# A change to a kernel

A Trainium2 kernel in raw Bass. Each change is traced through the code before it is run; then its result is given, and at the end why.

## The inputs

The reference program's inputs, by name, type and shape:

~~~text
x: float32 [4, 256, 128]
ctx_768: float32 [4, 512, 96]
g_xattn: float32 [2]
g_ffn: float32 [2]
L0_xattn_Wq: float32 [128, 128]
L0_xattn_bq: float32 [128]
L0_xattn_Wk: float32 [96, 128]
L0_xattn_bk: float32 [128]
L0_xattn_Wv: float32 [96, 128]
L0_xattn_bv: float32 [128]
L0_ffn_w_gate: float32 [352, 128]
L0_ffn_w_up: float32 [352, 128]
L0_ffn_w_down: float32 [128, 352]
L1_xattn_Wq: float32 [128, 128]
L1_xattn_bq: float32 [128]
L1_xattn_Wk: float32 [96, 128]
L1_xattn_bk: float32 [128]
L1_xattn_Wv: float32 [96, 128]
L1_xattn_bv: float32 [128]
L1_xattn_W1: float32 [128, 256]
L1_xattn_b1: float32 [256]
L1_xattn_W2: float32 [256, 128]
L1_xattn_b2: float32 [128]
L1_ffn_Wr: float32 [128, 8]
L1_ffn_W1: float32 [8, 128, 512]
L1_ffn_b1: float32 [8, 512]
L1_ffn_W2: float32 [8, 512, 128]
L1_ffn_b2: float32 [8, 128]
~~~

## The kernel

This version passes the check below. Parts that the changes do not touch are left out, as marked.

~~~python
from contextlib import ExitStack
import concourse.bass as bass
from concourse import mybir
ALU = mybir.AluOpType
ACT = mybir.ActivationFunctionType
AX_X = mybir.AxisListType.X
F32 = mybir.dt.float32
BF16 = mybir.dt.bfloat16
I32 = mybir.dt.int32
U32 = mybir.dt.uint32
P = 128
B, LQ, D = 4, 256, 128
LK, DT = 512, 96
NT = LQ // P
NC = LK // P
H, DH = 16, 8
HG, NG = 4, 4
FI = 352
QB = 16
E, F = 8, 512
# ... lines 21 to 26 stand in the diff
K_PARTS = [0, 1, 2, 0, 1, 0]
STACK = len(Q_PARTS) * DH
FILL = 112
ROWS = FILL + 3
FIRST = FILL - STACK
PAY = 2 * D + 4
# ... lines 33 to 77 left out
        self.sem, self.names, self.made = sem, names, 0
# ... lines 79 to 116 left out
def flamingo_kernel(nc, a):
    out = a["out"]
    with ExitStack() as ctx:
        def sb(name, shape, dt=F32):
            return ctx.enter_context(nc.sbuf_tensor(name, shape, dt))
        def pb(name, shape, dt=F32):
            return ctx.enter_context(nc.psum_tensor(name, shape, dt))
        def sem(name):
            return ctx.enter_context(nc.semaphore(name))
# ... lines 126 to 129 left out
        ident = sb("ident", [P, P])
        identb = sb("identb", [P, P], BF16)
        ones = sb("ones", [P, P])
        onesb = sb("onesb", [P, P], BF16)
# ... lines 134 to 154 left out
        ff_b2 = sb("ff_b2", [P, D])
        ff_b2g = sb("ff_b2g", [P, D])
        NQW = 6 * D + FI
# ... lines 158 to 164 stand in the diff
        ctxT = sb("ctxT", [DT + 1, LK])
        k0T = sb("k0T", [P, LK])
        k1T = sb("k1T", [P, LK])
# ... lines 168 to 212 left out
        b_rows = ks[0:3, 0:E * (F + D)]
# ... lines 214 to 217 left out
        pT = sb("pT", [P, 2 * HG * NC * LQ])
# ... lines 219 to 228 left out
        b12, b12r = room(F + D)[0:E], room(F + D)[0:E]
# ... lines 230 to 258 left out
        skipped = sb("skipped", [P, TILES * E])
        t_exp = sb("t_exp", [P, TILES])
        t_off = sb("t_off", [P, TILES])
        t_used = sb("t_used", [P, TILES])
        t_row = sb("t_row", [P, TILES])
        t_row2 = sb("t_row2", [P, TILES])
        t_row3 = sb("t_row3", [P, TILES])
        exp_i = sb("exp_i", [P, 2 * TILES], I32)
        ids = sb("ids", [P, TILES], I32)
# ... lines 268 to 282 stand in the diff
        psD = pb("psD", [P, 512])
        psG = pb("psG", [P, 512])
        psX = pb("psX", [P, 512])
# ... lines 286 to 305 left out
        qw_loaded, ew_loaded, b12_loaded = sem("qw_loaded"), sem("ew_loaded"), sem("b12_loaded")
# ... lines 307 to 317 left out
                                                                       sem("bqs_ready"))
        plan_dve = sem("plan_dve")
        first_ids_loaded = [sem(f"ids_loaded{k}") for k in range(RING)]
# ... lines 321 to 328 stand in the diff
            m = ap.shape[1]
            return ap.rearrange("p (m o) -> p m o", o=1).broadcast_to([ap.shape[0], m, n])
        def stacked(x, g, w, first=0, last=ROWS):
            return x[first:last, g * HG * w:(g + 1) * HG * w]
        block = ctx.enter_context(nc.Block())
        def load_ctx(sp, b):
            sp.dma_start(r3(ctx_in[:, :], NC), a["ctx_768"][b].rearrange("(c p) d -> p c d", p=P)
                         ).then_inc(ctx_loaded, 16)
        def store_parts(sp, b, dram, parts, w, stored):
            n, o = len(Q_PARTS), 0
            for k in range(3):
                sp.dma_start(dram[(b * n + o) * P:(b * n + o + 3 - k) * P, :].rearrange("(s p) m -> p s m", p=P),
                             parts[k]).then_inc(stored, 16)
                o += 3 - k
        def load_parts(sp, b, dst, dram, g, w):
# ... lines 344 to 365 stand in the diff
                if len(src.shape) == 1:
                    src = src.rearrange("(a d) -> a d", a=1) if dst.shape[0] == 1 else src.rearrange("(d a) -> d a", a=1)
                sp.dma_start(dst, src).then_inc(loaded, 16)
            load_ctx(sp, 0)
            load(wk0[0:DT, :], a["L0_xattn_Wk"], wk_loaded)
            load(wk0[DT:DT + 1, :], a["L0_xattn_bk"], wk_loaded)
            load(bq[:, 0:1], a["L0_xattn_bq"], wq_loaded)
            load(wv0[0:DT, :], a["L0_xattn_Wv"], wv_loaded)
            load(wv0[DT:DT + 1, :], a["L0_xattn_bv"], wv_loaded)
            sp.wait_ge(pad_ready, 1)
# ... lines 376 to 391 left out
            sp.wait_ge(*ape.after(0, "ctxT"))
# ... lines 393 to 397 left out
            load(ff_w1[:, :], a["L1_xattn_W1"], w_loaded)
            load(ff_b1[:, 0:1], a["L1_xattn_b1"][0:P], w_loaded)
            load(ff_b1[:, 1:2], a["L1_xattn_b1"][P:2 * P], w_loaded)
            load(ff_w2[:, :, :], a["L1_xattn_W2"].rearrange("(c p) d -> p c d", p=P), w_loaded)
            load(ff_b2[:, :], a["L1_xattn_b2"].partition_broadcast(P), w_loaded)
            load(wr[:, :], a["L1_ffn_Wr"], w_loaded)
            sp.wait_ge(ones_done, 1)
            sp.wait_ge(stacks_cleared, 2)
# ... lines 406 to 412 stand in the diff
                if 0 < b < B - 1:
                    sp.wait_ge(*ape.after(b, "ctxT"))
                    load_ctx(sp, b + 1)
            def k1_store(b):
                sp.wait_ge(*k1_parts.after(b, "k1c"))
                p = r3(k1p[:, :], 3)
                store_parts(sp, b, k_parts, (p, p[:, 0:2, :], p[:, 0:1, :]), LK, kp_stored)
            def q1_store(b):
                sp.wait_ge(*q1_parts.after(b, "q1c"))
                p = r3(q1p[:, :], 3)
                store_parts(sp, b, q_parts, (p, p[:, 1:3, :], p[:, 2:3, :]), LQ, qp_stored)
            def load_group(g):
                def f(b):
                    if g == 0:
                        sp.wait_ge(kp_stored, 48 * (b + 1))
                    if b:
                        sp.wait_ge(*scoresT.after(b - 1, f"e{g}_7"))
                    load_parts(sp, b, ks, k_parts, g, LK)
                    if g == 0:
                        sp.wait_ge(qp_stored, 48 * (b + 1))
                    load_parts(sp, b, qs, q_parts, g, LQ)
                return f
            def n_move(g):
                def f(b):
                    sp.wait_ge(*copied.after(b, f"g{g}"))
# ... lines 438 to 440 left out
            def experts_in(b):
                if b == 0:
                    sp.wait_ge(bias_dve, 4)
                    for s, part in enumerate((b12a, b12b, b12c)):
                        sp.dma_start(b_rows[s:s + 1, :], part).then_inc(b_rows_loaded, 16)
            def dest(b):
                sp.wait_ge(*tdve.after(b, "gate"))
                sp.dma_start(row_dram[b * LQ:(b + 1) * LQ, :].rearrange("(t p) c -> p t c", t=NT),
                             r3(pay[:, :], NT)).then_inc(rows_stored, 16)
            shares = {"ctxT": ctxT, "k1_store": k1_store, "q1_store": q1_store, "up0": experts_in, "dest": dest}
            for g in range(NG):
# ... lines 452 to 458 stand in the diff
            return nc.tensor.matmul(o, l, r, start=start, stop=stop, **k)
        def mm4(o, l, r, start=True, stop=True):
# ... lines 461 to 464 left out
        def transposes(o, i, n, w=P):
            for c in range(n):
                last = nc.tensor.transpose(o[:, c * P:(c + 1) * P], i[:, c * w:(c + 1) * w], ident[:, :])
            return last
        def pe_steps(pe):
# ... lines 470 to 482 left out
            def _(b):
# ... lines 484 to 487 left out
                mm4(psD[:, :], wk0[:, :], ctxT[:, :]).then_inc(*ape.step(b, "k0"))
            @step("k1")
            def _(b):
# ... lines 491 to 493 left out
                mm4(psX[:, :], wk1[:, :], ctxT[:, :]).then_inc(*kv_pe.step(b, "k1"))
# ... lines 495 to 507 left out
            def _(b):
                pe.wait_ge(*aact.after(b, "k0"))
                pe.wait_ge(*aact.after(b, "a_ln1"))
                transposes(psD, ln_a, NT).then_inc(*ape.step(b, "aT"))
            @step("q0")
            def _(b):
# ... lines 514 to 516 left out
                mm4(psD[:, 0:LQ], wq0[:, :], lnT[:, :]).then_inc(*ape.step(b, "q0"))
            for t in range(NT):
                @step(f"s{t}")
                def _(b, t=t):
                    pe.wait_ge(*(aact.after(b, "q0") if t == 0 else adve.after(b, "x10")))
                    mm4(psD[:, :], q0T[:, t * P:(t + 1) * P], k0T[:, :]).then_inc(*ape.step(b, f"s{t}"))
                @step(f"pT{t}")
                def _(b, t=t):
                    pe.wait_ge(*aact.after(b, f"p{t}"))
                    transposes(psD, p0, NC).then_inc(*ape.step(b, f"pT{t}"))
                @step(f"pv{t}")
                def _(b, t=t):
                    if t == 0:
                        pe.wait_ge(*kv_act.after(b, "v0"))
                    pe.wait_ge(*aact.after(b, f"pT{t}"))
# ... lines 532 to 535 left out
            def _(b):
# ... lines 537 to 539 left out
                transposes(psA, w_add, 4).then_inc(set_pe, 1)
                transposes(psA[:, 512:1024], w_add[:, 512:1024], 2).then_inc(set_pe, 1)
# ... lines 542 to 547 left out
            def _(b):
# ... lines 549 to 551 left out
                transposes(psG, xq, NT).then_inc(*bpe.step(b, "xqT"))
            for t in range(NT):
                @step(f"gate{t}")
                def _(b, t=t):
# ... lines 556 to 558 left out
                    mm4(psG[:, 0:FI], xqT[:, t * P:(t + 1) * P], guT[:, 0:FI]).then_inc(*bpe.step(b, f"gate{t}"))
                @step(f"up{t}")
                def _(b, t=t):
                    pe.wait_ge(*bdve.after(b, f"u{t}"))
                    mm4(psG[:, 0:FI], xqT[:, t * P:(t + 1) * P], guT[:, FI:2 * FI]).then_inc(*bpe.step(b, f"up{t}"))
# ... lines 564 to 580 left out
            def _(b):
                pe.wait_ge(*bact.after(b, "c_ln1"))
                transposes(psG, ln_c, NT).then_inc(*bpe.step(b, "cT"))
            @step("q1")
            def _(b):
                pe.wait_ge(*bact.after(b, "cT"))
                mm4(psG[:, 0:LQ], wq1[:, :], ln_cT[:, :]).then_inc(*bpe.step(b, "q1"))
# ... lines 588 to 671 left out
            def _(b):
                pe.wait_ge(*tdve.after(b, "o1"))
                transposes(psX, o1, NT).then_inc(*tpe.step(b, "outT"))
# ... lines 675 to 703 left out
            def _(b):
                pe.wait_ge(*tdve.after(b, "lsub"))
                mm(psX[:, 0:E], below[:, :], onehot[:, 0:E])
                mm(psX[:, E:2 * E], below[:, :], onehot[:, E:2 * E], True, False)
                mm(psX[:, E:2 * E], onesb[:, :], onehot[:, 0:E], False, True)
                for half in range(2):
                    mm(psX[:, (2 + half) * E:(3 + half) * E], onesb[:, :], onehot[:, 0:E], True, False)
                    last = mm(psX[:, (2 + half) * E:(3 + half) * E], onesb[:, :], onehot[:, E:2 * E], False, True)
                last.then_inc(*tpe.step(b, "rank"))
            return s
# ... lines 714 to 752 stand in the diff
            s = pe_steps(pe)
            v1_step = s["v1"]
            def v1(b):
# ... lines 756 to 774 stand in the diff
                o = n * NT + t
                nc.scalar.activation(dst(t), src(t), ACT.Identity, bias=shift[:, o:o + 1],
                                     scale=rstd[:, o:o + 1]).then_inc(*steps.step(b, f"{p}_ln{t}"))
        def act_steps(act):
# ... lines 779 to 798 left out
            for name, dst in (("ctxT", ctxT[0:DT, :]), ("k0", k0T[:, :])):
                @step(name)
                def _(b, name=name, dst=dst):
# ... lines 802 to 804 left out
                    nc.scalar.copy(dst, psD[0:dst.shape[0], :]).then_inc(*aact.step(b, name))
            @step("v0")
            def _(b):
# ... lines 808 to 810 left out
                nc.scalar.copy(v0[:, :], psX[:, :]).then_inc(*kv_act.step(b, "v0"))
            @step("k1")
            def _(b):
# ... lines 814 to 817 left out
                nc.scalar.copy(k1T[:, :], psX[:, :]).then_inc(*kv_act.step(b, "k1"))
                nc.scalar.copy(k1p[:, 0:LK], psX[:, :]).then_inc(*kv_act.step(b, "k1a"))
# ... lines 820 to 828 left out
            def _(b):
                act.wait_ge(*kv_pe.after(b, "v1"))
                nc.scalar.copy(v_all[:, b * NC * D:(b + 1) * NC * D],
                               psX[:, :]).then_inc(*kv_act.step(b, "v1"))
            @step("aT")
            def _(b):
                act.wait_ge(*ape.after(b, "aT"))
                nc.scalar.copy(lnT[:, :], psD[:, 0:LQ]).then_inc(*aact.step(b, "aT"))
# ... lines 837 to 843 left out
            for t in range(NT):
# ... lines 845 to 851 left out
                def _(b, t=t):
                    act.wait_ge(*ape.after(b, f"pT{t}"))
                    nc.scalar.copy(p0T[:, :], psD[:, :]).then_inc(*aact.step(b, f"pT{t}"))
                @step(f"gate{t}")
                def _(b, t=t):
                    act.wait_ge(*bpe.after(b, f"gate{t}"))
                    nc.scalar.activation(th[:, :], psG[:, 0:FI], ACT.Tanh, scale=0.5).then_inc(*bact.step(b, f"th{t}"))
                @step(f"hqT{t}")
                def _(b, t=t):
                    act.wait_ge(*bpe.after(b, f"hqT{t}"))
                    nc.scalar.copy(hqT[:, 0:2 * P], psG[:, 0:2 * P])
                    nc.scalar.copy(hqT[0:FI - 2 * P, 2 * P:3 * P],
                                   psG[0:FI - 2 * P, 2 * P:3 * P]).then_inc(*bact.step(b, f"hqT{t}"))
            @step("w_turn")
            def _(b):
# ... lines 867 to 869 left out
                nc.scalar.copy(guT[:, 0:512], psA[:, 0:512]).then_inc(set_act, 1)
                act.wait_ge(set_pe, 2)
                nc.scalar.copy(guT[:, 512:2 * FI], psA[:, 512:2 * FI]).then_inc(set_act, 1)
                act.wait_ge(set_pe, 3)
                nc.scalar.copy(downT[:, 0:2 * D], psB[:, 0:2 * D])
                nc.scalar.copy(downT[0:FI - 2 * P, 2 * D:3 * D], psB[0:FI - 2 * P, 2 * D:3 * D]).then_inc(set_act, 1)
            @step("xqT")
            def _(b):
                act.wait_ge(*bpe.after(b, "xqT"))
                nc.scalar.copy(xqT[:, :], psG[:, 0:LQ]).then_inc(*bact.step(b, "xqT"))
            @step("cT")
            def _(b):
                act.wait_ge(*bpe.after(b, "cT"))
                nc.scalar.copy(ln_cT[:, :], psG[:, 0:LQ]).then_inc(*bact.step(b, "cT"))
# ... lines 884 to 894 left out
            for g in range(NG):
# ... lines 896 to 909 left out
                def _(b, g=g):
# ... lines 911 to 915 left out
                    nc.scalar.copy(ou[:, g * LQ:(g + 1) * LQ], psC[:, 0:LQ]).then_inc(*ou_ready.step(b, f"g{g}"))
            @step("outT")
            def _(b):
                act.wait_ge(*tpe.after(b, "outT"))
                nc.scalar.copy(oT[:, :], psX[:, 0:LQ]).then_inc(*tact.step(b, "outT"))
            @step("w1")
            def _(b):
                act.wait_ge(*tpe.after(b, "w1"))
                for c in range(2):
                    nc.scalar.activation(hT[:, c * LQ:(c + 1) * LQ], psX[:, c * LQ:(c + 1) * LQ], ACT.Relu,
                                         bias=ff_b1[:, c:c + 1]).then_inc(*tact.step(b, f"h{c}"))
            @step("dT")
            def _(b):
                act.wait_ge(*tpe.after(b, "dT"))
                nc.scalar.copy(dT[:, :], psX[:, 0:LQ]).then_inc(*tact.step(b, "dT"))
            @step("route")
            def _(b):
# ... lines 933 to 942 stand in the diff
                act.dma_start(dst, src).then_inc(loaded, 16)
            load(r3(x_in[:, 0:LQ], NT), a["x"][0].rearrange("(t p) d -> p t d", p=P), x_loaded)
            load(wq0[:, :], a["L0_xattn_Wq"], wq_loaded)
            s = act_steps(act)
            v0_step = s["v0"]
            def v0_and_constants(b):
# ... lines 949 to 952 left out
                if b == 0:
                    act.wait_ge(w1_loaded, 64)
                    for dst, src in ((wk1[:, :], wk1_in), (wq1[:, :], wq1_in), (bq1_row, bq1_in)):
                        nc.scalar.copy(dst.rearrange("p (d h) -> p d h", h=H),
# ... lines 957 to 969 stand in the diff
                nc.vector.bn_stats(stat[:, o:o + 6], src(t)).then_inc(*steps.step(b, f"{p}_stat{t}"))
            for t in range(NT):
# ... lines 972 to 974 left out
        def quant_shares(dve, s, names, steps, pool, p, src, n, o, before=None):
            ob, nb = o // QB, n // QB
            amax, scale, bump, inv = (x[:, ob:ob + nb] for x in (q_amax, q_scale, q_bump, q_inv))
            norm, exp, add = (x[:, o:o + n] for x in (q_norm, q_exp, q_add))
# ... lines 979 to 982 left out
            def inverse(b):
# ... lines 984 to 987 left out
                nc.vector.tensor_scalar(bump, scale, 1.0 + 2.0 ** -22, None,
                                        ALU.mult).then_inc(*steps.step(b, f"{p}_bump"))
# ... lines 990 to 995 left out
            def magic(b):
                dve.wait_ge(*steps.after(b, f"{p}_exp"))
                nc.vector.tensor_scalar(exp, exp, 1.0, 1.5 * 2.0 ** 22, ALU.max,
                                        ALU.mult).then_inc(*steps.step(b, f"{p}_magic"))
            def plus(b):
                dve.wait_ge(*steps.after(b, f"{p}_magic"))
                nc.vector.tensor_tensor(add, norm, exp, ALU.add).then_inc(*steps.step(b, f"{p}_add"))
            def minus(b):
                dve.wait_ge(*steps.after(b, f"{p}_add"))
                nc.vector.tensor_tensor(add, add, exp, ALU.subtract).then_inc(*steps.step(b, f"{p}_sub"))
            s.update(zip(names, (largest, inverse, exponent, magic, plus, minus)))
        def dve_steps(dve):
# ... lines 1008 to 1019 left out
            for t in range(NT):
# ... lines 1021 to 1026 left out
                def _(b, t=t):
# ... lines 1028 to 1032 left out
                    nc.vector.tensor_tensor(rt0[:, t:t + 1], rs0[:, t:t + 1], tg[:, 0:1],
                                            ALU.mult).then_inc(*adve.step(b, f"rt{t}"))
                    dve.wait_ge(*adve.after(b, f"rt{t}"))
                    dve.wait_ge(*ape.after(b, f"pv{t}"))
                    nc.vector.scalar_tensor_tensor(x1(b, t), psD[:, 0:D], rt0[:, t:t + 1], x(b, t),
                                                   ALU.mult, ALU.add).then_inc(*adve.step(b, f"x1{t}"))
                @step(f"gate{t}")
                def _(b, t=t):
                    dve.wait_ge(*bact.after(b, f"th{t}"))
                    nc.vector.scalar_tensor_tensor(u[:, :], th[:, :], 1.0, psG[:, 0:FI], ALU.add,
                                                   ALU.mult).then_inc(*bdve.step(b, f"u{t}"))
                @step(f"up{t}")
                def _(b, t=t):
                    dve.wait_ge(*bdve.after(b, f"u{t}"))
                    dve.wait_ge(*bpe.after(b, f"up{t}"))
                    nc.vector.scalar_tensor_tensor(hid[:, t * FI:(t + 1) * FI], u[:, :], 0.5, psG[:, 0:FI],
                                                   ALU.mult, ALU.mult).then_inc(*bdve.step(b, f"h{t}"))
                @step(f"down{t}")
                def _(b, t=t):
                    dve.wait_ge(*bpe.after(b, f"down{t}"))
                    nc.vector.scalar_tensor_tensor(x2[:, b * LQ + t * P:b * LQ + (t + 1) * P], psG[:, 0:D], tg[:, 2:3],
                                                   x1(b, t), ALU.mult, ALU.add).then_inc(*bdve.step(b, f"x2{t}"))
                @step(f"oT{t}")
                def _(b, t=t):
# ... lines 1057 to 1061 left out
                    nc.vector.tensor_tensor(r3(o1[:, t * D:(t + 1) * D], H), o[:, :, 0:DH],
                                            wide(orc[:, t * H:(t + 1) * H], DH), ALU.mult).then_inc(*tdve.step(b, f"o{t}"))
# ... lines 1064 to 1125 left out
            def _(b):
                if b:
                    return
                dve.wait_ge(b12_loaded, 32)
                nc.vector.tensor_copy(b12a, b12).then_inc(bias_dve, 1)
                dve.wait_ge(bias_dve, 1)
                nc.vector.tensor_tensor(b12r, b12, b12a, ALU.subtract).then_inc(bias_dve, 1)
# ... lines 1133 to 1137 left out
                nc.vector.tensor_scalar(ff_b2g[:, :], ff_b2[:, :], tg[:, 1:2], None, ALU.mult).then_inc(set_dve, 1)
            for g in range(NG):
# ... lines 1140 to 1149 left out
                def _(b, g=g):
# ... lines 1151 to 1153 left out
                    nc.vector.tensor_copy(nmT[:, g * LQ:(g + 1) * LQ],
                                          psC[:, :].bitcast(BF16)[0:3 * HG, 0:LQ]).then_inc(*copied.step(b, f"g{g}"))
# ... lines 1156 to 1172 left out
            def _(b):
                dve.wait_ge(*tpe.after(b, "logit"))
                nc.vector.tensor_reduce(lmx[:, :], lg, AX_X, ALU.max).then_inc(*tdve.step(b, "lmx"))
# ... lines 1176 to 1181 left out
            def _(b):
                if b == 0:
                    dve.wait_ge(consts, CONSTS)
                dve.wait_ge(*tdve.after(b, "leq"))
                nc.vector.tensor_tensor(lrank[:, :], leq[:, :], first_w[:, :],
                                        ALU.mult).then_inc(*tdve.step(b, "lrank"))
# ... lines 1188 to 1193 left out
            def _(b):
                dve.wait_ge(*tdve.after(b, "lfirst"))
                nc.vector.tensor_tensor(r3(onehot[:, :], NT), r3(lrank[:, :], NT), wide(lfirst[:, :], E),
                                        ALU.is_equal).then_inc(*tdve.step(b, "onehot"))
# ... lines 1198 to 1200 left out
            def _(b):
                dve.wait_ge(*tact.after(b, "lexp"))
                nc.vector.tensor_reduce(lsum[:, :], r3(lexp[:, :], NT), AX_X, ALU.add).then_inc(*tdve.step(b, "lsum"))
            @step("gate")
            def _(b):
                dve.wait_ge(*tdve.after(b, "lsum"))
                done(nc.vector.reciprocal(pmax[:, :], lsum[:, :]), b, "pmax")
                nc.vector.tensor_scalar(pv[:, :, 2 * D:2 * D + 1], pmax[:, :].rearrange("p (t o) -> p t o", o=1),
                                        tg[:, 3:4], None, ALU.mult).then_inc(*tdve.step(b, "gate"))
            @step("rank")
            def _(b):
                dve.wait_ge(*tpe.after(b, "rank"))
                done(nc.vector.tensor_tensor(pos[:, :], psX[:, 0:NT * E], count[:, :], ALU.add), b, "pos")
                done(nc.vector.tensor_tensor(pick[:, :], pos[:, :], onehot[:, :], ALU.mult), b, "pick")
                done(nc.vector.tensor_reduce(dest[:, :], r3(pick[:, :], NT), AX_X, ALU.add), b, "dest")
                if b:
                    dve.wait_ge(ids_scattered, 16 * NT * b)
                nc.vector.tensor_copy(desti[:, :], dest[:, :]).then_inc(*tdve.step(b, "desti"))
# ... lines 1219 to 1237 stand in the diff
            dve.memset(pay[:, :], 0.0)
            dve.memset(ones_rows[:, :], 1.0).then_inc(ones_done, 1)
            nc.vector.memset(ctxT[DT:DT + 1, :], 1.0).then_inc(v_pad, 1)
# ... lines 1241 to 1244 left out
            def constants(b):
                if b == 0:
# ... lines 1247 to 1249 left out
                    nc.vector.tensor_scalar(bqs[:, 0:1], bq[:, 0:1], float(D) ** -0.5, None,
                                            ALU.mult).then_inc(bqs_ready, 1)
            def b12(b):
                b12_step(b)
                if b == 0:
# ... lines 1255 to 1260 stand in the diff
            s["a_ln"], s["b12"] = constants, b12
            walk(s)
            pn = [0]
            def plan(i, wait=True):
                pn[0] += 1
                i.then_inc(plan_dve, 1)
                if wait:
                    dve.wait_ge(plan_dve, pn[0])
# ... lines 1269 to 1279 left out
            plan(nc.vector.tensor_scalar(t_used[:, :].rearrange("p (k o) -> p k o", o=1),
                                         r3(passed[:, :], TILES)[:, :, E - 1:E], -1.0, 1.0, ALU.mult, ALU.add))
            plan(nc.vector.tensor_tensor(t_row[:, :], r3(tile_no[:, :], TILES)[:, :, 0:1].rearrange("p k o -> p (k o)"),
                                         t_off[:, :], ALU.subtract), False)
            plan(nc.vector.tensor_copy(exp_i[:, 0:TILES], t_exp[:, :]))
            plan(nc.vector.scalar_tensor_tensor(t_row2[:, :], t_exp[:, :], float(REGION // P), t_row[:, :], ALU.mult,
                                                ALU.add))
            plan(nc.vector.scalar_tensor_tensor(t_row3[:, :], t_row2[:, :], -float(E * REGION // P), t_used[:, :],
# ... lines 1288 to 1303 stand in the diff
            pool.wait_ge(*dsteps.after(b, f"{p}_mv1"))
            o = n * NT
            m = mv[:, 2 * o:2 * o + 2 * NT].rearrange("p (t c) -> p t c", c=2)
            nc.gpsimd.tensor_tensor(ve[:, o:o + NT].rearrange("p (t c) -> p t c", c=1), m[:, :, 1:2],
                                    eps_t[:, :].rearrange("p (t c) -> p t c", c=1),
                                    ALU.add).then_inc(*steps.step(b, f"{p}_ve"))
            pool.wait_ge(*steps.after(b, f"{p}_ve"))
            nc.gpsimd.tensor_tensor(neg_mean[:, o:o + NT].rearrange("p (t c) -> p t c", c=1), m[:, :, 0:1],
                                    neg_one[:, :].rearrange("p (t c) -> p t c", c=1),
                                    ALU.mult).then_inc(*steps.step(b, f"{p}_neg"))
# ... lines 1314 to 1316 left out
            nc.gpsimd.tensor_tensor(shift[:, o:o + NT], neg_mean[:, o:o + NT], rstd[:, o:o + NT],
                                    ALU.mult).then_inc(*steps.step(b, f"{p}_shift"))
# ... lines 1319 to 1326 left out
        def pool_norm(pool, b, steps, dsteps, p, src, n, o=0):
            pool.wait_ge(*dsteps.after(b, f"{p}_inv"))
            nc.gpsimd.tensor_tensor(q_norm[:, o:o + n].rearrange("p (n i) -> p n i", i=QB),
                                    src.rearrange("p (n i) -> p n i", i=QB), wide(q_inv[:, o // QB:(o + n) // QB], QB),
                                    ALU.mult).then_inc(*steps.step(b, f"{p}_norm"))
        def pool_out(pool, b, steps, dsteps, p, dst, n, o=0):
            pool.wait_ge(*dsteps.after(b, f"{p}_sub"))
            nc.gpsimd.tensor_tensor(dst.rearrange("p (n i) -> p n i", i=QB),
                                    q_add[:, o:o + n].rearrange("p (n i) -> p n i", i=QB),
                                    wide(q_scale[:, o // QB:(o + n) // QB], QB),
                                    ALU.mult).then_inc(*steps.step(b, f"{p}_out"))
        def pool_steps(pool):
# ... lines 1339 to 1406 left out
            def _(b):
# ... lines 1408 to 1412 left out
                nc.gpsimd.tensor_tensor(r3(x2b[:, :], NT), r3(x2[:, b * LQ:(b + 1) * LQ], NT),
                                        ff_b2g[:, :].rearrange("p (o d) -> p o d", o=1).broadcast_to([P, NT, D]),
                                        ALU.add).then_inc(*x2b_ready.step(b, "x2b"))
# ... lines 1416 to 1419 left out
            def _(b):
                if b:
                    pool.wait_ge(ids_scattered, 16 * NT * b)
                nc.gpsimd.tensor_copy(r3(token_now[:, :], NT), wide(token_id[:, b * NT:(b + 1) * NT], IDW)).then_inc(*tpool.step(b, "tokens"))
# ... lines 1424 to 1433 left out
        def _(pool):
            def const(i):
                i.then_inc(consts, 1)
                pool.wait_ge(consts, len(made) + 1)
                made.append(1)
# ... lines 1439 to 1446 left out
            const(nc.gpsimd.affine_select(out=below[:, :], in_=onesb[:, :], compare_op=ALU.is_gt, fill=0.0, base=0,
                                          pattern=[[1, P]], channel_multiplier=-1))
            const(nc.gpsimd.memset(neg_half[:, :], -0.5))
            const(nc.gpsimd.memset(eps_t[:, :], EPS))
            const(nc.gpsimd.memset(neg_one[:, :], -1.0))
            const(nc.gpsimd.iota(first_w[:, :], [[0, NT], [-1, E]], base=E, channel_multiplier=0,
                                 allow_small_or_imprecise_dtypes=True))
            const(nc.gpsimd.iota(region_base[:, :], [[0, NT], [REGION, E]], base=0, channel_multiplier=0,
                                 allow_small_or_imprecise_dtypes=True))
# ... lines 1456 to 1461 stand in the diff
            for k in range(CLEAR):
                pool.dma_start(cleared[k], no_token).then_inc(table_cleared, 16)
            pool.dma_start(row_dram[T:T + P, :], zero_rows).then_inc(table_cleared, 16)
# ... lines 1465 to 1473 left out
            def gather(k):
                u = k % RING
                nc.gpsimd.indirect_dma_start(xg[:, u * PAY:(u + 1) * PAY], None, row_dram[:, :],
                                             bass.IndirectOffsetOnAxis(ids[:, k:k + 1].bitcast(U32), 0)
                                             ).then_inc(rows_gathered[u], 16)
            for k in range(RING):
                pool.wait_ge(first_ids_loaded[k], 16)
# ... lines 1481 to 1487 stand in the diff
                middle = RING + (TILES - RING) // 2
                if k == 0:
                    pool.wait_ge(ids_loaded[0], 16 * (middle - RING))
                if k + RING == middle:
                    pool.wait_ge(ids_loaded[1], 16 * (TILES - middle))
                if k + RING < TILES:
# ... lines 1494 to 1512 left out
~~~

## The check

Each version is built for the chip and then run in the instruction-level simulator with its race detector on. The run must end, and the outputs must be finite and agree with the reference within bounds. A version can fail by a data race, a semaphore race, a deadlock, NaN or inf, wrong values, a read of memory that it has not written, or a refusal by the build. The simulator fills memory that was never written with NaN and refuses most reads of bytes that still belong to an earlier tile.

## Change 1, to the kernel above

~~~diff
--- before.py
+++ after.py
@@ -21,6 +21,7 @@
 T = B * LQ
 TILES = T // P + E - 1
 RING = 5
+FC = F // P
 REGION = T
 EPS = 1e-5
 Q_PARTS = [2, 1, 0, 1, 0, 0]
@@ -158,7 +159,11 @@
         guT = sb("guT", [P, 2 * FI])
         downT = sb("downT", [P, 3 * D])
         wr = sb("wr", [P, E])
-        w1e = sb("w1e", [P, E * F])
+        w1s = sb("w1s", [P, RING * F])
+        b1T = sb("b1T", [P, FC * E])
+        exp_no = sb("exp_no", [P, TILES * E])
+        t_is = sb("t_is", [P, TILES * E])
+        b1_tiles = sb("b1_tiles", [P, TILES * FC])
         w2e = sb("w2e", [P, E * F])
         ctx_in = sb("ctx_in", [P, NC * DT])
         x_in = sb("x_in", [P, B * LQ])
@@ -268,15 +273,15 @@
         xg = pT[:, 0:RING * PAY]
         o = RING * (PAY + D)
         xgT = pT[:, o:o + RING * P]
-        eh = pT[:, o + RING * P:o + RING * (P + F)]
-        ehT = pT[:, o + RING * (P + F):o + RING * (P + 2 * F)]
+        ehT = pT[:, o + RING * P:o + RING * (P + F)]
+        b1_pick = pT[:, o + RING * (P + F):o + RING * (P + F) + TILES * FC * E]
         eo = pT[:, RING * PAY:RING * (PAY + D)]
         tg = sb("tg", [P, 4])
         NONE = (E * REGION + P) * IDW // (CLEAR * P)
         no_token = ou[:, 0:NONE].bitcast(I32)
         zero_rows = ou[:, NG * LQ - PAY:NG * LQ]
         PLAN = 14
-        CONSTS = 15
+        CONSTS = 16
         psA = pb("psA", [P, 2 * 512])
         psB = pb("psB", [P, 2 * 512])
         psC = pb("psC", [P, 512])
@@ -321,8 +326,10 @@
         ids_loaded = [sem("middle_ids_loaded"), sem("last_ids_loaded")]
         rows_gathered = [sem(f"rows_gathered{u}") for u in range(RING)]
         out_scattered = [sem(f"out_scattered{u}") for u in range(RING)]
-        e_turned, e_up, e_hturned, e_down = sem("e_turned"), sem("e_up"), sem("e_hturned"), sem("e_down")
-        e_xT, e_act, e_hT, e_out = sem("e_xT"), sem("e_act"), sem("e_hT"), sem("e_out")
+        e_turned, e_up, e_down = sem("e_turned"), sem("e_up"), sem("e_down")
+        e_xT, e_act, e_out = sem("e_xT"), sem("e_act"), sem("e_out")
+        w1_slot_loaded = [sem(f"w1_slot_loaded{u}") for u in range(RING)]
+        bias_dve2, b1_ready = sem("tile_bias_dve"), sem("tile_bias_ready")
         def r3(ap, n):
             return ap.rearrange("p (n i) -> p n i", n=n)
         def wide(ap, n):
@@ -344,22 +351,21 @@
             n = len(Q_PARTS)
             src = dram[b * n * P:(b + 1) * n * P, :].rearrange("(r h) m -> r h m", h=H)[:, g * HG:(g + 1) * HG, :]
             sp.dma_start(r3(stacked(dst, g, w, FIRST, FILL), HG), src).then_inc(qk_loaded[g], 16)
-        def load_ids(eng, half):
+        def load_ids(eng):
             def row_of(k):
                 return eng.value_load(exp_i[0:1, bass.ds(k + TILES, 1)], min_val=0, max_val=E * REGION)
             def load(k, row, loaded):
                 eng.dma_start(ids[:, bass.ds(k, 1)], slot_token[bass.ds(row, P), 0:1],
                               allow_slow_non_contiguous=True).then_inc(loaded, 16)
             eng.wait_ge(plan_dve, PLAN)
-            rows = {k: row_of(k) for k in range(half, RING, 2)}
+            rows = {k: row_of(k) for k in range(RING)}
             eng.wait_ge(ids_scattered, 16 * B * NT)
             for k in rows:
                 load(k, rows[k], first_ids_loaded[k])
-            if half == 0:
-                middle = RING + (TILES - RING) // 2
-                for part, (first, last) in enumerate(((RING, middle), (middle, TILES))):
-                    with eng.Fori(first, last) as k:
-                        load(k, row_of(k), ids_loaded[part])
+            middle = RING + (TILES - RING) // 2
+            for part, (first, last) in enumerate(((RING, middle), (middle, TILES))):
+                with eng.Fori(first, last) as k:
+                    load(k, row_of(k), ids_loaded[part])
         @block.sync
         def _(sp):
             def load(dst, src, loaded):
@@ -406,7 +412,6 @@
             sp.dma_start(r3(ks[FILL:ROWS, :], H),
                          ones_rows[:, :].rearrange("s (o m) -> s o m", o=1).broadcast_to([3, H, LK])
                          ).then_inc(ks_ones, 16)
-            sp.dma_start(r3(w1e[:, :], E), a["L1_ffn_W1"].rearrange("e d f -> d e f")).then_inc(ew_loaded, 16)
             sp.dma_start(w2e[:, :].rearrange("p (e c d) -> p (e c) d", e=E, d=D),
                          a["L1_ffn_W2"].rearrange("e (c p) d -> p (e c) d", p=P)).then_inc(ew_loaded, 16)
             def ctxT(b):
@@ -452,7 +457,7 @@
                 shares[f"load{g}"] = load_group(g)
                 shares[f"n_move{g}"] = n_move(g)
             walk(shares)
-            load_ids(sp, 0)
+            load_ids(sp)
             for u in range(RING):
                 sp.wait_ge(out_scattered[u], 16 * (TILES // RING))
         def mm(o, l, r, start=True, stop=True, **k):
@@ -714,39 +719,36 @@
         def slot(x, u, w):
             u = u % RING
             return x[:, u * w:(u + 1) * w]
-        def up_bank(u):
-            u = u % RING
-            return (psA[:, 0:512], psA[:, 512:1024], psB[:, 512:1024], psG[:, :], psX[:, :])[u]
+        def up_bank(k):
+            return (psA[:, 0:512], psA[:, 512:1024], psB[:, 0:512], psB[:, 512:1024])[k % 4]
+        def turn_bank(k):
+            return (psD[:, 0:P], psX[:, 0:P])[k % 2]
+        def down_bank(k):
+            return (psC[:, 0:D], psG[:, 0:D])[k % 2]
         def tile_expert(pe, k):
             return pe.value_load(exp_i[0:1, bass.ds(k, 1)], min_val=0, max_val=E - 1)
-        def pe_turn(pe, i, u):
-            pe.wait_ge(rows_gathered[u % RING], 16 * (i + u // RING) + 16)
-            nc.tensor.transpose(psD[:, 0:P], slot(xg, u, PAY)[:, 0:D], ident[:, :]).then_inc(e_turned, 1)
-        def pe_up(pe, i, u, e):
-            k = RING * i + u
+        def pe_turn(pe, k):
+            pe.wait_ge(rows_gathered[k % RING], 16 * (k // RING) + 16)
+            if k >= 2:
+                pe.wait_ge(e_xT, k - 1)
+            nc.tensor.transpose(turn_bank(k), slot(xg, k, PAY)[:, 0:D], ident[:, :]).then_inc(e_turned, 1)
+        def pe_up(pe, k):
             pe.wait_ge(e_xT, k + 1)
-            mm(up_bank(u), slot(xgT, u, P), w1e[:, bass.ds(e * F, F)], True, False)
-            mm(up_bank(u), onesb[0:3, :], b_rows[:, bass.ds(e * (F + D), F)], False, True).then_inc(e_up, 1)
-        def pe_tiles(pe, i, last=False):
-            ex = [tile_expert(pe, RING * i), tile_expert(pe, RING * i + 1)]
-            for u in range(RING):
-                pe_tile(pe, i, u, ex, not last or u + 1 < RING, not last or u + 2 < RING)
-        def pe_tile(pe, i, u, ex, up, turn):
-            k = RING * i + u
-            pe.wait_ge(e_act, k + 1)
-            transposes(psB, slot(eh, u, F), 4).then_inc(e_hturned, 1)
-            if up:
-                pe_up(pe, i, u + 1, ex[u + 1])
-            if turn:
-                pe_turn(pe, i, u + 2)
-                if u + 2 <= RING:
-                    ex.append(tile_expert(pe, k + 2))
-            e = ex[u]
-            pe.wait_ge(e_hT, k + 1)
-            pe.wait_ge(e_out, k + 1)
-            for c in range(4):
-                mm(psC[:, 0:D], slot(ehT, u, F)[:, c * P:(c + 1) * P], w2e[:, bass.ds(e * F + c * D, D)], c == 0, False)
-            mm(psC[:, 0:D], onesb[0:3, :], b_rows[:, bass.ds(e * (F + D) + F, D)], False, True).then_inc(e_down, 1)
+            pe.wait_ge(w1_slot_loaded[k % RING], 16 * (k // RING) + 16)
+            if k >= 4:
+                pe.wait_ge(e_act, FC * (k - 3))
+            for c in range(FC):
+                mm(up_bank(k)[:, c * P:(c + 1) * P], slot(w1s, k, F)[:, c * P:(c + 1) * P],
+                   slot(xgT, k, P)).then_inc(e_up, 1)
+        def pe_down(pe, k, e):
+            if k >= 2:
+                pe.wait_ge(e_out, k - 1)
+            mm(down_bank(k), onesb[0:3, :], b_rows[:, bass.ds(e * (F + D) + F, D)], True, False)
+            for c in range(FC):
+                pe.wait_ge(e_act, FC * k + c + 1)
+                last = mm(down_bank(k), slot(ehT, k, F)[:, c * P:(c + 1) * P], w2e[:, bass.ds(e * F + c * D, D)], False,
+                          c == FC - 1)
+            last.then_inc(e_down, 1)
         @block.tensor
         def _(pe):
             pe.wait_ge(consts, 2)
@@ -756,19 +758,29 @@
                 if b == 0:
                     pe.wait_ge(consts, CONSTS)
                     pe.wait_ge(perm_ready, 3)
+                    pe.wait_ge(b12_loaded, 32)
+                    for c in range(FC):
+                        nc.tensor.transpose(psB[:, 520 + c * E:520 + (c + 1) * E], b12[:, c * P:(c + 1) * P],
+                                            ident[0:E, 0:E])
                     mm(psB[:, 512:513], bq1_row, ones[0:1, 0:1]).then_inc(bq1_ready, 1)
                 v1_step(b)
             s["v1"] = v1
             walk(s)
-            pe.wait_ge(ew_loaded, 32)
+            pe.wait_ge(ew_loaded, 16)
             pe.wait_ge(b_rows_loaded, 48)
             pe.wait_ge(plan_dve, PLAN)
-            pe_turn(pe, 0, 0)
-            pe_up(pe, 0, 0, tile_expert(pe, 0))
-            pe_turn(pe, 0, 1)
-            with pe.Fori(0, TILES // RING - 1) as i:
-                pe_tiles(pe, i)
-            pe_tiles(pe, TILES // RING - 1, last=True)
+            experts = {0: tile_expert(pe, 0), 1: tile_expert(pe, 1)}
+            pe_turn(pe, 0)
+            pe_up(pe, 0)
+            pe_turn(pe, 1)
+            for k in range(TILES):
+                if k + 2 < TILES:
+                    pe_turn(pe, k + 2)
+                if k + 1 < TILES:
+                    pe_up(pe, k + 1)
+                if k + 2 < TILES:
+                    experts[k + 2] = tile_expert(pe, k + 2)
+                pe_down(pe, k, experts.pop(k))
         def act_ln(act, b, p, n, src, dst, steps, pool):
             act.wait_ge(*pool.after(b, f"{p}_shift"))
             for t in range(NT):
@@ -933,10 +945,17 @@
                 act.wait_ge(*tdve.after(b, "lsub"))
                 nc.scalar.activation(lexp[:, :], lsub[:, :], ACT.Exp).then_inc(*tact.step(b, "lexp"))
             return s
-        def act_tile(act, i, u):
-            k = RING * i + u
-            act.wait_ge(e_up, k + 1)
-            nc.scalar.activation(slot(eh, u, F), up_bank(u), ACT.Gelu).then_inc(e_act, 1)
+        def w1_load(act, k):
+            e = act.value_load(exp_i[0:1, bass.ds(k, 1)], min_val=0, max_val=E - 1)
+            act.dma_start(slot(w1s, k, F), a["L1_ffn_W1"][bass.ds(e, 1)].rearrange("o d f -> (o d) f")
+                          ).then_inc(w1_slot_loaded[k % RING], 16)
+        def act_tile(act, k):
+            for c in range(FC):
+                act.wait_ge(e_up, FC * k + c + 1)
+                nc.scalar.activation(slot(ehT, k, F)[:, c * P:(c + 1) * P], up_bank(k)[:, c * P:(c + 1) * P], ACT.Gelu,
+                                     bias=b1_tiles[:, k * FC + c:k * FC + c + 1]).then_inc(e_act, 1)
+            if k + RING < TILES:
+                w1_load(act, k + RING)
         @block.scalar
         def _(act):
             def load(dst, src, loaded):
@@ -957,13 +976,13 @@
                                        src.rearrange("p (h d) -> p d h", h=H)).then_inc(perm_ready, 1)
             s["v0"] = v0_and_constants
             walk(s)
-            load_ids(act, 1)
+            act.wait_ge(plan_dve, PLAN)
+            for k in range(RING):
+                w1_load(act, k)
             nc.scalar.activation(th[:, 0:1], gains[:, 0:1], ACT.Gelu)
-            for u in range(RING):
-                act_tile(act, 0, u)
-            with act.Fori(1, TILES // RING) as i:
-                for u in range(RING):
-                    act_tile(act, i, u)
+            act.wait_ge(b1_ready, 1)
+            for k in range(TILES):
+                act_tile(act, k)
         def dve_stat(dve, b, steps, p, src, n):
             for t in range(NT):
                 o = (n * NT + t) * 6
@@ -1219,19 +1238,18 @@
                 nc.vector.tensor_tensor(count[:, :], psX[:, 2 * E:4 * E], count[:, :],
                                         ALU.add).then_inc(*tdve.step(b, "count"))
             return s
-        def dve_turned(dve, i, u):
-            dve.wait_ge(e_turned, RING * i + u + 1)
-            nc.vector.tensor_copy(slot(xgT, u, P), psD[:, 0:P]).then_inc(e_xT, 1)
-        def dve_tile(dve, i, u, turn=True):
-            k = RING * i + u
-            dve.wait_ge(e_hturned, k + 1)
-            nc.vector.tensor_copy(slot(ehT, u, F), psB[:, 0:F]).then_inc(e_hT, 1)
-            if turn:
-                dve_turned(dve, i, u + 2)
+        def dve_turned(dve, k):
+            dve.wait_ge(e_turned, k + 1)
+            nc.vector.tensor_copy(slot(xgT, k, P), turn_bank(k)).then_inc(e_xT, 1)
+        def dve_tile(dve, k):
+            u = k % RING
+            if k + 2 < TILES:
+                dve_turned(dve, k + 2)
             dve.wait_ge(e_down, k + 1)
-            if not (isinstance(i, int) and i == 0):
-                dve.wait_ge(out_scattered[u], 16 * i)
-            nc.vector.scalar_tensor_tensor(eo[:, u * D:(u + 1) * D], psC[:, 0:D], xg[:, u * PAY + 2 * D:u * PAY + 2 * D + 1],
+            if k >= RING:
+                dve.wait_ge(out_scattered[u], 16 * (k // RING))
+            nc.vector.scalar_tensor_tensor(eo[:, u * D:(u + 1) * D], down_bank(k),
+                                           xg[:, u * PAY + 2 * D:u * PAY + 2 * D + 1],
                                            xg[:, u * PAY + D:u * PAY + 2 * D], ALU.mult, ALU.add).then_inc(e_out, 1)
         @block.vector
         def _(dve):
@@ -1255,6 +1273,7 @@
                     dve.wait_ge(bq1_ready, 1)
                     nc.vector.tensor_scalar(bqs[:, 1:2], psB[:, 512:513], float(DH) ** -0.5, None,
                                             ALU.mult).then_inc(bqs_ready, 1)
+                    nc.vector.tensor_copy(b1T[:, :], psB[:, 520:520 + FC * E]).then_inc(bias_dve2, 1)
                     dve.wait_ge(consts, CONSTS)
                     nc.vector.tensor_copy(count[:, :], region_base[:, :]).then_inc(set_dve, 1)
             b12_step = s["b12"]
@@ -1288,16 +1307,23 @@
                                                 ALU.add, ALU.mult))
             plan(nc.vector.tensor_scalar(exp_i[:, TILES:2 * TILES], t_row3[:, :], float(P), float(E * REGION), ALU.mult,
                                          ALU.add))
-            dve.sem_inc(e_out, 1)
-            dve_turned(dve, 0, 0)
-            dve_turned(dve, 0, 1)
-            for u in range(RING):
-                dve_tile(dve, 0, u)
-            with dve.Fori(1, TILES // RING - 1) as i:
-                for u in range(RING):
-                    dve_tile(dve, i, u)
-            for u in range(RING):
-                dve_tile(dve, TILES // RING - 1, u, turn=u + 2 < RING)
+            tiles = t_exp[:, :].rearrange("p (k o) -> p k o", o=1).broadcast_to([P, TILES, E])
+            nc.vector.tensor_tensor(r3(t_is[:, :], TILES), tiles, r3(exp_no[:, :], TILES), ALU.is_equal
+                                    ).then_inc(bias_dve2, 1)
+            dve.wait_ge(bias_dve2, 2)
+            nc.vector.tensor_tensor(b1_pick.rearrange("p (k c e) -> p k c e", k=TILES, c=FC),
+                                    t_is[:, :].rearrange("p (k o e) -> p k o e", k=TILES, o=1
+                                                         ).broadcast_to([P, TILES, FC, E]),
+                                    b1T[:, :].rearrange("p (o c e) -> p o c e", o=1, c=FC
+                                                        ).broadcast_to([P, TILES, FC, E]), ALU.mult
+                                    ).then_inc(bias_dve2, 1)
+            dve.wait_ge(bias_dve2, 3)
+            nc.vector.tensor_reduce(b1_tiles[:, :], b1_pick.rearrange("p (n e) -> p n e", e=E), AX_X, ALU.add
+                                    ).then_inc(b1_ready, 1)
+            dve_turned(dve, 0)
+            dve_turned(dve, 1)
+            for k in range(TILES):
+                dve_tile(dve, k)
         def pool_rstd(pool, b, p, n, steps, dsteps):
             if b == 0 and p == "a":
                 pool.wait_ge(consts, CONSTS)
@@ -1456,6 +1482,8 @@
             const(nc.gpsimd.iota(token_id[:, :], [[P, B * NT]], base=0, channel_multiplier=1))
             const(nc.gpsimd.iota(tile_no[:, :], [[1, TILES], [0, E]], base=0, channel_multiplier=0,
                                  allow_small_or_imprecise_dtypes=True))
+            const(nc.gpsimd.iota(exp_no[:, :], [[0, TILES], [1, E]], base=0, channel_multiplier=0,
+                                 allow_small_or_imprecise_dtypes=True))
             const(nc.gpsimd.memset(zero_rows, 0.0))
             const(nc.gpsimd.iota(no_token, [[0, NONE]], base=T, channel_multiplier=0))
             cleared = slot_token.rearrange("(k p n) o -> k p (n o)", k=CLEAR, p=P)
@@ -1481,7 +1509,7 @@
                 gather(k)
             for k in range(TILES):
                 u = k % RING
-                pool.wait_ge(e_out, k + 2)
+                pool.wait_ge(e_out, k + 1)
                 nc.gpsimd.indirect_dma_start(out, bass.IndirectOffsetOnAxis(ids[:, k:k + 1].bitcast(U32), 0),
                                              eo[:, u * D:(u + 1) * D], None, bounds_check=T - 1,
                                              oob_is_err=False).then_inc(out_scattered[u], 16)
~~~

### Trace

1. The diff, hunk by hunk.
- `FC = F // P` = 4. With T = 1024, TILES = 8 + 8 - 1 = 15 and RING = 5.
- `w1e` is replaced by `w1s` (5 slots of 512), `b1T`, `exp_no`, `t_is` and `b1_tiles`.
- In `pT`, `eh` goes, `ehT` moves down and `b1_pick` is new. CONSTS becomes 16.
- `e_hturned` and `e_hT` go; `w1_slot_loaded`, `bias_dve2` and `b1_ready` are new.
- `load_ids` runs on SP alone, for all five first rows.
- The `w1e` load on `ew_loaded` is removed.
- The PE expert loop is rewritten: `up_bank` k % 4 in psA and psB, `turn_bank` psD/psX, `down_bank` psC/psG.
- `v1` gains four transposes of `b12` into `psB[:, 520:552]`; `ew_loaded` is awaited at 16.
- ACT gains `w1_load` and a Gelu per 128-column chunk with a bias.
- DVE gains the `b1T` copy and the three ops that build `b1_tiles`; the seed `dve.sem_inc(e_out, 1)` goes.
- Pool gains the `exp_no` iota; the scatter waits for `e_out >= k + 1`.

2. Space and layout. SBUF shrinks: `w1e` held 4096 floats per partition, and the new tensors hold 2560 + 32 + 120 + 120 + 60 = 2892. `pT` has 2·4·4·256 = 8192 columns. PAY = 260, so o = 5·388 = 1940. `xgT` is 1940 to 2580, `ehT` 2580 to 5140, `b1_pick` 5140 to 5620. All lie inside and are disjoint.

3. Counts. One `const` is added and CONSTS rises by one. `ew_loaded` keeps one printed DMA, `w2e`, and 16 matches it. Without the seed, `e_out` equals k + 1 after `dve_tile(k)`, which is the value Pool now waits for. `pe_down(k)` waits for `e_out >= k - 1`, tile k - 2, the previous reader of the same `down_bank`. `pe_turn(k)` waits for `e_xT >= k - 1`, the copy of tile k - 2 out of the same `turn_bank`.

4. Is there a cycle? At k = 0 PE issues turn 2 (needs `e_xT >= 1`), up 1 (`e_xT >= 2`) and down 0 (`e_act` 1 to 4). DVE runs `dve_turned` 0, 1, 2 and then waits for `e_down >= 1`. At k = 3, turn 5 needs `rows_gathered[0] >= 32`. That gather follows Pool's `e_out >= 1`, and tile 0 was finished three trips earlier. At k = 4, up 5 needs `w1_slot_loaded[0] >= 32`, issued at the end of `act_tile(0)`. At k = 14 only down 14 remains, with `e_act >= 60`, the total of 15·4. Every printed wait is reachable.

5. Ring reuse. `w1_load(act, k + 5)` overwrites `w1s` slot k after ACT has passed `e_up >= 4k + 4`, so all four matmuls that read the slot have completed. The Gelu of tile 5 overwrites `ehT` slot 0, which down 0 read. It waits for `e_up >= 21`, a matmul issued at k = 4, after down 0. The Trainium skill, "PSUM — Partial Sum Buffer", states that matmuls start and complete in program order, which orders the pair. `xgT` slot 0 is rewritten by `dve_turned(5)` after `e_turned >= 6`, a PE instruction later than up 0. Up 4 reuses `psA[:, 0:512]` behind `e_act >= FC * (4 - 3)` = 4, the last Gelu of tile 0.

6. The bias path. `b12` has E = 8 partitions, so each transpose takes [8, 128] with `ident[0:8, 0:8]` and gives [128, 8] in fp32, after `b12_loaded >= 32`. The columns 520 to 552 avoid column 512. The matmul after them has start set, which clears written-bits and leaves data in place. It carries `bq1_ready`, and DVE waits for that before the `b1T` copy. `t_is` increments `bias_dve2` to 2 and the product waits for 2, which also covers `b1T` (increment 1). The reduce waits for 3, and ACT waits for `b1_ready`. The layout (k, c, e) reduced over e gives index `k * FC + c`, as the Gelu bias reads it. The lines that place `b12` through `room` are left out, as is the step order around psB bank 1, so its earlier users cannot be traced.

7. Shapes of the up product. `mm(o, l, r)` computes l transposed times r. Here l is W1[d, 128 f-columns] and r is `xgT`[d, tokens], so the output has f on partitions, which suits a per-partition bias and the lhsT of the down matmul. The down group starts with the bias matmul (start set) and accumulates four chunks in a bank of its own.

8. Does ACT read an up bank while PE still writes it? `up_bank(k)` is 512 fp32 columns, 2048 bytes, exactly one bank. For k = 0 the four matmuls write `psA[:, 0:128]`, `128:256`, `256:384` and `384:512`, all 128 partitions, and each ends in `.then_inc(e_up, 1)`. `act_tile` waits with `act.wait_ge(e_up, FC * k + c + 1)`. For k = 0, c = 0 that value is 1, met when the first matmul alone is complete. The Gelu then reads `psA[:, 0:128]`.

9. What orders that read against matmuls c = 1, 2, 3? In `pe_up` the waits on `e_xT`, `w1_slot_loaded` and `e_act` all stand before the `for c` loop, and no wait lies between the four matmuls. For k < 4 there is no `e_act` wait at all. For k = 7 the wait is `e_act >= 16`, the end of tile 3, not of tile 7. ACT's first Gelu of tile 7 waits for `e_up >= 29` while the writes that bring 30 to 32 are free to run. The last tile has the same shape: wait 57, writes up to 60. The earlier version incremented `e_up` once, on the final matmul into the bank, so its Gelu began after all writes.

10. Do disjoint columns save it? The Trainium skill, "PSUM — Partial Sum Buffer", states that two engines on one bank and quadrant collide even at different addresses, and that guards must go by bank, not by address. Reader and writer both span all four quadrants. So the ScalarE read of chunk 0 and the TensorE writes of chunks 1 to 3 are unordered accesses to one bank, and likewise chunk 1 against chunks 2 and 3.

11. Remaining places. `load_ids` on SP keeps its `plan_dve` and `ids_scattered` waits and gives each `first_ids_loaded[k]` one DMA. `w1_load` reads `exp_i` after `plan_dve >= PLAN`. Five `value_load` registers on SP in place of three, and unrolled ones on ACT and PE, are new register use; on register counts the Trainium skill does not say.

12. Weighing. The counts, ring reuse and bias path close on the lines quoted. The missing edge of steps 8 to 10 is present on every schedule, from tile 0 onward: no semaphore puts the Gelu on `psA[:, 0:128]` after the matmul into `psA[:, 128:256]`. A build refusal over registers would come earlier, but no printed line shows one. The forecast is a PSUM bank conflict between ScalarE and TensorE in `up_bank(0)`, reported as a data race.

Verdict before the run: it fails with a data race (chance of passing: 14 in 100).

### Result

The version failed with a data race.

~~~text
PsumBankConflict: PSUM bank conflict (core 0): Activation READ(psA) and the earlier PE WRITE(psA) both use PSUM bank 0, partitions 0-31, and nothing orders them: the earlier instruction is PE instruction #1479 and engine Activation is only synchronized with PE instructions through #1476.
Prior Instruction I-2387 :  PE Matmult out=[dt.float32@psA_set+384:[[1024, 128], [1, 128]]] in=[dt.float32@pT_set+1940:[[8192, 128], [1, 128]], dt.float32@w1s_set+384:[[2560, 128], [1, 128]]] start_tensor_calc=True stop_tensor_calc=True tile_size=(128, 128) tile_position=(0, 0)  update:S[e_up]++1
Current Instruction I-3959 : ACT Activation wait:S[e_up]>=1 out=[dt.float32@pT_set+2580:[[8192, 128], [1, 128]]] in=[dt.float32@psA_set:[[1024, 128], [1, 128]], dt.float32@b1_tiles_set:[[60, 128], [1, 1]], 1, 0] func=ActivationFunctionType.Gelu  update:S[e_act]++1
~~~

## Trying a fix

Steps 8 to 10 found this fault. ACT's read of `psA` behind `e_up>=1` meets PE #1479, the matmul into column 384 of bank 0, while ACT is synchronized only through #1476. All four matmuls must precede the tile's first Gelu.

~~~diff
--- before.py
+++ after.py
@@ -951,6 +951,6 @@
                           ).then_inc(w1_slot_loaded[k % RING], 16)
         def act_tile(act, k):
+            act.wait_ge(e_up, FC * (k + 1))
             for c in range(FC):
-                act.wait_ge(e_up, FC * k + c + 1)
                 nc.scalar.activation(slot(ehT, k, F)[:, c * P:(c + 1) * P], up_bank(k)[:, c * P:(c + 1) * P], ACT.Gelu,
                                      bias=b1_tiles[:, k * FC + c:k * FC + c + 1]).then_inc(e_act, 1)
~~~

The count `FC * (k + 1)` arrives only after the last matmul into `up_bank(k)`, and tile k + 4 already waits for all four Gelus of tile k, so each bank changes hands whole. PE can finish all four matmuls without a Gelu of that tile, so no cycle appears. Turn and down banks alternate behind `e_xT` and `e_out`. The remaining risk is a later fault in ring reuse, gathering or values that the stop at tile 0 hid. Chance of passing: 87 in 100.

The patched version passed the check.

The pass confirms that the wait for `FC * (k + 1)` closes the bank conflict, and the check found no later fault; the patched version was not run on a chip. The patch cures the fault. It gives up the overlap of a tile's first Gelus with its remaining matmuls. "All four matmuls must precede the tile's first Gelu" is stricter than the rule: each later matmul could instead wait for the Gelu before it, or the four chunks could lie in different banks. The printed code shows no other place to mend.

## Why change 1 failed

The deciding rule is in the Trainium skill, "PSUM — Partial Sum Buffer": two engines on one bank and quadrant collide even at disjoint columns. In the kernel before the change, one `e_up` increment, on the last matmul into the bank, protected the Gelu.

A chip can be harmed where the two accesses overlap in time: that page reports a collision error, status 1004, and wrong data for colliding reads (not run on a chip).

The trace in hindsight. Steps 8 to 10 decided it and hold. Steps 4 and 6 rested partly on left-out lines: the later `gather` call, the placing of `b12` by `room`, and the earlier users of psB's second bank. The patched version passed with those lines as they stand. The doubt about registers in step 11 was settled by the first run, since the build accepted the kernel and the run reached the expert loop. The trace named no second fault, and the run of the patched version showed none.

To carry over. When a change splits one PSUM bank into column chunks and signals after each matmul, check that every write into that bank and quadrant is ordered against the read, not only the write of its own columns: either the awaited value covers the write, or the write waits for the read.
